# Perceiver network with cross-attention, self-attention, gradient steps and routed experts

A Trainium2 kernel in Tile, and a series of changes to it. Each change is traced through the code, then its result is given.

The kernel keeps eight token tiles of 128 rows in SBUF and passes them through a first cross-attention, a self-attention block, a second cross-attention, a chain of per-tile gradient steps, and a routed expert layer. `Beside` holds two generators, `steps` and `inputs`, and emits their pieces between the matmuls of the second cross-attention and of the experts; tile t of `inputs` waits for `net.stepped`, and tile t of `steps` for `scan.ready`. `inputs` scatters each token's two routed rows to DRAM and counts the rows per expert, from which `blocks` builds tables of 128-row blocks for 7 full, 7 begun and 9 late blocks. SP reads a table with `value_load` and loads weights into four slots, TensorE multiplies into PSUM, ScalarE and VectorE form the gated product, and GpSimd adds results into `out` by indirect DMA. Semaphores and slots are placed automatically, and the experts are written under `tc.manual_schedule()`, which keeps each engine in the order of the code.

## The inputs

The reference program's inputs, by name, type and shape:

~~~text
x: float32 [16, 64, 256]
ctx_768: float32 [16, 1601, 192]
L0_xattn_wq: float32 [256, 256]
L0_xattn_bq: float32 [256]
L0_xattn_wk: float32 [192, 256]
L0_xattn_bk: float32 [256]
L0_xattn_wv: float32 [192, 256]
L0_xattn_bv: float32 [256]
L0_xattn_wo: float32 [256, 256]
L0_xattn_bo: float32 [256]
L0_attn_norm_w: float32 [256]
L0_attn_Wq: float32 [256, 1024]
L0_attn_Wkv: float32 [256, 1024]
L0_attn_Wout: float32 [512, 256]
L0_attn_q_gamma: float32 [16, 64]
L0_attn_k_gamma: float32 [8, 64]
L0_ffn_w1: float32 [256, 1024]
L0_ffn_b1: float32 [1024]
L0_ffn_w2: float32 [1024, 256]
L0_ffn_b2: float32 [256]
L1_xattn_Wq: float32 [256, 512]
L1_xattn_Wk: float32 [192, 512]
L1_xattn_Wv: float32 [192, 512]
L1_xattn_Wo: float32 [512, 256]
L1_xattn_bo: float32 [256]
L1_attn_t_k: float32 [256, 256]
L1_attn_t_v: float32 [256, 256]
L1_attn_t_q: float32 [256, 256]
L1_attn_W1: float32 [64, 256]
L1_attn_b1: float32 [64]
L1_attn_W2: float32 [256, 64]
L1_attn_b2: float32 [256]
L1_ffn_ln_gamma: float32 [256]
L1_ffn_ln_beta: float32 [256]
L1_ffn_router_w: float32 [8, 256]
L1_ffn_gate_up_w: float32 [8, 1536, 256]
L1_ffn_down_w: float32 [8, 256, 768]
L1_ffn_shared_gate_up_w: float32 [512, 256]
L1_ffn_shared_down_w: float32 [256, 256]
~~~

## The kernel

This version passes the check below. Parts that the changes do not touch are left out, as marked.

~~~python
import math
from contextlib import ExitStack
import concourse.bass as bass
import concourse.tile as tile
from concourse import mybir
from concourse._compat import with_exitstack
from concourse.bass_utils import run_bass_kernel_spmd
from concourse.masks import make_identity
F32 = mybir.dt.float32
I32 = mybir.dt.int32
BF16 = mybir.dt.bfloat16
AF = mybir.ActivationFunctionType
ALU = mybir.AluOpType
AX = mybir.AxisListType
PSUM = bass.MemoryType.PSUM
P = 128
B, N, D = 16, 64, 256
NT = B * N // P
S, DC = 1601, 192
DH = DC // 2
NCH = (S + P - 1) // P
SA = 801
SP = NCH * P
HALF = 7 * P
SCORES = [(0, 448), (896, 1249), (448, 896), (1249, 1601)]
PARTS = [(0, 401), (400, 801), (801, 1201), (1201, 1601)]
CHUNKS = [(0, 4), (4, 7), (7, 10), (10, 13)]
NE, FE, FS = 8, 768, 256
WE = 2 * 2 * FE + FE // P * D
CAP = B * N
SPARE = NE * CAP
FULL, BEGUN, LATE = 7, 7, 9
BLOCKS = FULL + BEGUN + LATE
XW = D + 2
LN_EPS = 1e-5
RMS_EPS = 2.0**-23
F32_MAX = 3.4028234663852886e38
C_BQ, C_BK, C_BV, C_NORM, C_B1, C_GAMMA, C_BETA, C_GQ, C_GK, C_END = 0, 2, 4, 6, 8, 16, 18, 20, 28, 32
ERF_P = [
# ... lines 40 to 47 left out
ERF_Q = [
# ... lines 49 to 54 left out
def chunk_rows(k):
    return min(P, S - k * P)
class Perceiver:
    def __init__(self, tc, ctx, a, out):
        self.tc, self.nc, self.a, self.out = tc, tc.nc, a, out
        self.pool = ctx.enter_context(tc.tile_pool(name="resident", bufs=1))
        self.small = ctx.enter_context(tc.tile_pool(name="small", bufs=4))
        self.turn = 0
    def evacuate(self, out, in_):
        self.turn += 1
        if self.turn % 2:
            self.nc.vector.tensor_copy(out, in_)
        else:
            self.nc.scalar.copy(out, in_)
    def load(self, pool, shape, src, tag):
        t = pool.tile(shape, F32, tag=tag, name=tag)
        self.nc.sync.dma_start(t, src)
        return t
    def token_tiles(self):
        return [self.pool.tile([P, D], F32, tag=f"xn{t}", name=f"xn{t}") for t in range(NT)]
    def transposed_tiles(self):
        return [
            self.pool.tile([P, 2, 512], F32, tag=f"xt{h}", name=f"xt{h}") for h in range(2)
        ]
    def inverse_root(self, out, in_):
        self.nc.scalar.activation(in_, in_, AF.Sqrt)
        self.nc.vector.reciprocal(out, in_)
    def add_row(self, t, row):
        self.nc.gpsimd.tensor_tensor(self.x[t], self.x[t], self.rows[:, row, :], ALU.add)
    def accumulate(self, ps, pairs):
        n = len(pairs)
        for i, (lhsT, rhs) in enumerate(pairs):
            self.nc.tensor.matmul(ps, lhsT, rhs, start=i == 0, stop=i == n - 1)
    def start(self):
        nc, a, pool = self.nc, self.a, self.pool
        self.x = [pool.tile([P, D], F32, tag=f"x{t}", name=f"x{t}") for t in range(NT)]
# ... lines 91 to 94 left out
        self.ident = pool.tile([P, P], F32, tag="ident", name="ident")
        make_identity(nc, self.ident)
    def load_x(self, t):
        self.nc.sync.dma_start(self.x[t], self.a["x"][t * P : (t + 1) * P, :])
    def start_later(self):
# ... lines 100 to 103 left out
        self.rows = pool.tile([P, 3, D], F32, tag="rows", name="rows")
# ... lines 105 to 108 left out
    def cross0(self, later, make):
        nc, tc, a = self.nc, self.tc, self.a
        units = 2 * B
        with ExitStack() as ctx:
            sb = ctx.enter_context(tc.tile_pool(name="c0", bufs=2))
            one = ctx.enter_context(tc.tile_pool(name="c0q", bufs=1))
            ps_s = ctx.enter_context(tc.tile_pool(name="c0s", bufs=1, space=PSUM))
            ps_p = ctx.enter_context(tc.tile_pool(name="c0p", bufs=2, space=PSUM))
            pi = one.tile([P, 1], I32, tag="pi", name="pi")
            nc.gpsimd.iota(pi, [[0, 1]], base=0, channel_multiplier=1)
            nc.vector.tensor_scalar(pi, pi, 16, None, ALU.bitwise_and)
            mask = one.tile([P, 2], F32, tag="mask", name="mask")
# ... lines 121 to 123 left out
            ident16 = one.tile([P, P], BF16, tag="ident16", name="ident16")
            nc.vector.tensor_copy(ident16, self.ident)
            ones16 = one.tile([P, P], BF16, tag="ones16", name="ones16")
            nc.gpsimd.memset(ones16, 1.0)
            parts = [one.tile([P, 4, 32], BF16, tag=f"m{i}", name=f"m{i}") for i in range(2)]
            for t in parts:
                nc.gpsimd.memset(t, 0.0)
            kts = [one.tile([P, SP], F32, tag=f"kt{i}", name=f"kt{i}") for i in range(3)]
            for t in kts:
                nc.gpsimd.memset(t[:, S:], 0.0)
            vts = [one.tile([P, NCH, 8, 32], F32, tag=f"vt{i}", name=f"vt{i}") for i in range(2)]
            for t in vts:
                nc.gpsimd.memset(t[:, :, :, 16:], 1.0)
            mv = one.tile([P, NT, 2], F32, tag="mv", name="mv")
            rs = one.tile([P, NT], F32, tag="rs", name="rs")
            q = [one.tile([P, B, P], F32, tag=f"q{c}", name=f"q{c}") for c in range(2)]
            xns, xts = {}, {}
            def moments(t0, t1):
                for t in range(t0, t1):
                    st = self.small.tile([P, 6], F32, tag="st", name="st")
                    nc.vector.bn_stats(st, self.x[t])
                    nc.vector.bn_aggr(mv[:, t, :], st)
                var = self.small.tile([P, NT], F32, tag="var", name="var", bufs=2)[:, t0:t1]
                nc.vector.tensor_scalar(var, mv[:, t0:t1, 1], LN_EPS, None, ALU.add)
                self.inverse_root(rs[:, t0:t1], var)
            def norm(t):
                xns[t] = sb.tile([P, D], F32, tag="xn", name="xn", bufs=1)
                nc.vector.tensor_scalar(
                    xns[t], self.x[t], mv[:, t, 0:1], rs[:, t : t + 1], ALU.subtract, ALU.mult
                )
            def by_width(t):
                ps = ps_p.tile([P, 2, P], F32, tag="tr", name="kv")
                for c in range(2):
                    nc.tensor.transpose(ps[:, c, :], xns[t][:, c * P : (c + 1) * P], self.ident)
                xts[t] = sb.tile([P, 2, P], F32, tag="xt", name="xt", bufs=1)
                self.evacuate(xts[t], ps)
            def queries(t, c):
                ps = ps_p.tile([P, P], F32, tag="tr", name="kv")
# ... lines 162 to 176 left out
            def load(b):
                main = sb.tile([P, SP], F32, tag="ctm0", name="ctm0")
                rest = sb.tile([P, HALF], F32, tag="ctr0", name="ctr0")
                nc.sync.dma_start(main, a["ctx_m"][b])
                nc.sync.dma_start(rest, a["ctx_h"][b])
                cts[b] = main, rest
            def rest_at(row):
                return slice(0, 64) if row < HALF else slice(64, 128), row % HALF
            def keys(u, n):
                (main, rest), c = cts[u // 2], slice(u % 2 * P, (u % 2 + 1) * P)
                parts = SCORES[2 * n : 2 * n + 2]
                made = [ps_p.tile([P, 512], F32, tag="tr", name="kv") for _ in parts]
# ... lines 189 to 208 left out
            def values(u, n):
                (main, rest), c = cts[u // 2], slice(u % 2 * P, (u % 2 + 1) * P)
                groups = CHUNKS[n], CHUNKS[n + 2]
                made = [ps_p.tile([P, 4, P], F32, tag="tr", name="kv") for _ in groups]
# ... lines 213 to 239 left out
            def scores(u, pp, n, later):
                lo, hi = SCORES[n]
                s = ps_s.tile([P, 2, 512], F32, tag="s", name="s")
# ... lines 243 to 252 left out
                if n == 0:
                    mxs[u, pp] = self.small.tile([P, 2, 4], F32, tag="mx", name="mx")
# ... lines 255 to 257 left out
            def maxima(u, pp):
                nm = self.small.tile([P, 2], F32, tag="nm", name="nm")
                nc.vector.tensor_reduce(nm, mxs.pop((u, pp)), AX.X, ALU.max, negate=True)
                to = parts[pp][:, 2 * pp : 2 * pp + 2, :]
                rest = self.small.tile([P, 2], F32, tag="rest", name="rest")
# ... lines 263 to 266 left out
            def maxima_by_row(u, pp):
                if u not in mts:
                    mts[u] = sb.tile([P, P], BF16, tag="mt", name="mt", bufs=3)
                r = slice(64 * pp, 64 * pp + 64)
                ps = ps_s.tile([P, P], BF16, tag="x", name="x")
                nc.tensor.transpose(ps, parts[pp].rearrange("p j r -> p (j r)"), ident16)
                nc.vector.tensor_copy(mts[u][r, :], ps[r, :])
            def weights_fill(u, pp, n):
                lo, hi = CHUNKS[n]
                w = ps_s.tile([P, 2, 4, P], F32, tag="w", name="w")
# ... lines 277 to 298 left out
            def weights_exp(u, pp, n, w):
                lo, hi = CHUNKS[n]
                if (u, n) not in pts:
                    pts[u, n] = sb.tile([P, 4, 4, P], F32, tag="pt", name="pt", bufs=3)
                nc.scalar.activation(
                    pts[u, n][:, 2 * pp : 2 * pp + 2, : hi - lo, :], w[:, :, : hi - lo, :], AF.Exp
                )
            def weigh(u, n):
                if n == 0:
                    os[u] = ps_s.tile([P, P], F32, tag="o", name="o")
# ... lines 309 to 322 left out
                if n == 3:
                    sums[u] = sb.tile([P, P], F32, tag="os", name="os")
                    nc.scalar.copy(sums[u], os.pop(u))
            def finish(u):
                b, c = u // 2, u % 2
                ps = ps_s.tile([P, 4, 32], F32, tag="x", name="x")
                nc.tensor.transpose(ps.rearrange("p j d -> p (j d)"), sums.pop(u), self.ident)
                den = self.small.tile([P, 4], F32, tag="den", name="den")
# ... lines 331 to 341 left out
            def kv(name):
                return ps_p.tile([P, 512], F32, tag="tr", name=name)
            def due(t, first, period=1):
                u, m = divmod(t - first, 8)
                return (u, m) if 0 <= u < units and m % period == 0 else None
# ... lines 347 to 357 left out
                    def fill(t=t, made=made):
                        if d := due(t, 10):
                            u, m = d
                            made.append((u, (m + 1) % 2, m // 2))
                            made.append(weights_fill(*made[0]))
# ... lines 363 to 413 left out
    def cross0_sums(self, t, pool, psum):
# ... lines 415 to 419 left out
        self.ats[t] = pool.tile([P, 2, P], F32, tag="at0", name="at0", bufs=1)
# ... lines 421 to 425 left out
    def cross0_output(self, t, psum):
        m = psum("xo")[:, :D]
        self.accumulate(m, [(self.ats[t][:, k, :], self.wo[:, k, :]) for k in range(2)])
        self.nc.vector.tensor_tensor(self.x[t], m, self.x[t], ALU.add)
    def load_self(self, pool):
# ... lines 431 to 440 left out
        self.vs = [pool.tile([P, 8, 65], F32, tag=f"v{i}", name=f"v{i}") for i in range(2)]
        for t in self.vs:
            nc.gpsimd.memset(t[:, :, 64:], 1.0)
    def load_early(self, pool):
# ... lines 445 to 448 left out
        self.cns = [
            pool.tile([P, NCH, DC + 1], F32, tag=f"cn{i}", name=f"cn{i}", bufs=1) for i in range(2)
# ... lines 451 to 454 left out
    def load_context(self, b):
        nc, a = self.nc, self.a
        main = self.early.tile([P, S], F32, tag="ctm", name="ctm")
        rest = self.early.tile([P, SA], F32, tag="ctr", name="ctr")
# ... lines 459 to 467 left out
    def norm(self, pool, tag, t, scale, bias):
        mv = self.moments(t)
        var = self.small.tile([P, 1], F32, tag="var1", name="var1")
        self.nc.vector.tensor_scalar(var, mv[:, 1:2], scale, bias, ALU.mult, ALU.add)
        xs = pool.tile([P, D], F32, tag=tag, name="xs")
        self.normalized([xs], t, mv, var)
        return xs
    def by_width(self, m, xs, to, copy):
        for c in range(2):
            self.nc.tensor.transpose(
                m[:, c * P : (c + 1) * P], xs[:, c * P : (c + 1) * P], self.ident
            )
        copy(to, m[:, : 2 * P].rearrange("p (c n) -> p c n", c=2))
    def middle(self, make):
        nc, tc = self.nc, self.tc
        H = 8
        with ExitStack() as ctx:
            sb = ctx.enter_context(tc.tile_pool(name="sa", bufs=2, reuse_waits="tile"))
            one = ctx.enter_context(tc.tile_pool(name="sa1", bufs=1, reuse_waits="tile"))
            ps_q = ctx.enter_context(tc.tile_pool(name="saq", bufs=3, space=PSUM, reuse_waits="tile"))
            ps_y = ctx.enter_context(tc.tile_pool(name="say", bufs=1, space=PSUM, reuse_waits="tile"))
            ps_m = ctx.enter_context(tc.tile_pool(name="sam", bufs=4, space=PSUM, reuse_waits="tile"))
            mask = one.tile([P, N], F32, tag="mask", name="mask")
# ... lines 491 to 502 left out
            stack = one.tile([P, N], F32, tag="stack", name="stack")
            nc.vector.tensor_tensor(stack, self.ident[:, :N], self.ident[:, N:], ALU.add)
            gam, gk = (one.tile([P, n], F32, tag=f"gam{n}", name=f"gam{n}") for n in (8, 4))
# ... lines 506 to 511 left out
            def psum(name):
                return ps_m.tile([P, 512], F32, tag="m", name=name)
            def projected(name):
                return ps_q.tile([P, 512], F32, tag="q", name=name)
            feed = FeedForward(
                self, sb, psum, lambda: ps_y.tile([P, D], F32, tag="y", name="y")
            )
            qts, kts, ps, os, ats = ({} for _ in range(5))
            def project(t, n):
                make.project(t, n, psum if n == 3 else projected)
            def turn_keys(t):
# ... lines 523 to 529 left out
                kts[t] = sb.tile([P, 4, P], F32, tag="kt", name="kt", bufs=1)
                nc.scalar.copy(kts[t], m.rearrange("p (m n) -> p m n", m=4))
            def turn_queries(t, n):
                if n == 0:
                    qts[t] = sb.tile([P, 8, P], F32, tag="qt", name="qt", bufs=1)
# ... lines 535 to 547 left out
            def scores(t):
# ... lines 549 to 562 left out
                p = ps[t] = sb.tile([P, 2, 4, 2 * N], F32, tag="p", name="p", bufs=1)
# ... lines 564 to 570 left out
            def attend(t):
# ... lines 572 to 583 left out
                o = os[t] = sb.tile([P, 2, H, 64], F32, tag="o", name="o", bufs=1)
                for i, m in enumerate(made):
                    m = m[:, : 4 * 65].rearrange("p (h d) -> p h d", d=65)
                    den = self.small.tile([P, 4], F32, tag="den", name="den")
# ... lines 588 to 594 left out
            def join(t):
# ... lines 596 to 606 left out
                ats[t] = sb.tile([P, 4, P], F32, tag="at", name="at", bufs=1)
                nc.scalar.copy(ats[t], m.rearrange("p m b n -> p m (b n)"))
            def attention_out(t):
                m = psum("y")[:, :D]
                at = ats.pop(t)
                self.accumulate(m, [(at[:, k, :], self.so[:, k, :]) for k in range(4)])
                nc.vector.tensor_tensor(self.x[t], m, self.x[t], ALU.add)
            def turn1(t):
                make.turn1(t, psum)
            def last_of_cross0(t, n):
                if n == 0:
                    self.cross0_sums(t, sb, psum)
                else:
                    self.cross0_output(t, psum)
            def next_queries(t, lo, hi):
                if lo < 0:
                    self.queries(0, psum)
                for h in range(max(lo, 0), hi):
                    self.queries_by_width(0, h, psum)
            last = NT - 1
            def each(*pieces):
                for f, t, *more in pieces:
                    if 0 <= t < NT and (f, t) not in ((feed.norm2, last), (feed.norm3, last - 1)):
                        f(t, *more)
# ... lines 631 to 670 left out
    def load_cross1(self):
        a, pool = self.a, self.pool
        self.yq = self.load(pool, [P, 2, 512], a["x1_wq"].rearrange("(k p) n -> p k n", p=P), "wa")
        self.yk = self.load(pool, [P, 4, D], a["x1_wkt"].rearrange("(k p) n -> p k n", p=P), "wb")
        self.yv = self.load(
            pool, [DH, 2, 512], a["x1_wv"].rearrange("(k p) n -> p k n", p=DH), "wc"
        )
        self.yo = self.load(pool, [P, 4, D], a["x1_wo"].rearrange("(k p) n -> p k n", p=P), "wd")
    def queries(self, t, psum):
# ... lines 680 to 689 left out
        self.qts[t] = self.early.tile([P, 4, P], F32, tag="qt", name="qt")
        self.evacuate(self.qts[t], m)
    def queries_by_width(self, t, h, psum):
        if h == 0:
            self.qws[t] = self.early.tile([P, 2, 2, 8, N], F32, tag="qw", name="qw")
# ... lines 695 to 712 left out
    def cross1(self, ps_m, scan, early):
        nc, tc, a = self.nc, self.tc, self.a
        units = 4 * B
        with ExitStack() as ctx:
            sb = ctx.enter_context(tc.tile_pool(name="c1", bufs=2, reuse_waits="tile"))
            ps_s = ctx.enter_context(tc.tile_pool(name="c1s", bufs=2, space=PSUM, reuse_waits="tile"))
            ps_w = ctx.enter_context(tc.tile_pool(name="c1w", bufs=2, space=PSUM, reuse_waits="tile"))
            cts, cns, qws = self.cts, self.cns, self.qws
            ss, ps, pts, us, uts, ats = ({} for _ in range(6))
            def turned(name):
                return ps_m.tile([P, 512], F32, tag="tr", name=name)
            feed = FeedForward(
# ... lines 725 to 727 left out
                lambda: ps_m.tile([P, D], F32, tag="tr", name="y"),
                ("at", "at", "pt", "p"),
            ).rest()
            def queries_of(v, i):
                b, j = divmod(v, 4)
                return qws[b // 2][:, i, b % 2, 2 * j : 2 * j + 2, :].rearrange("p e q -> p (e q)")
            def scores_main(v):
                ss[v] = [ps_s.tile([P, 2, 512], F32, tag="s", name=f"s{n}") for n in range(2)]
# ... lines 736 to 754 left out
            def weights(v):
                s0, s1 = ss.pop(v)
                mx = self.small.tile([P, 2], F32, tag="mx", name="mx")
                nc.vector.tensor_reduce(mx[:, 0:1], s0[:, :, :401], AX.XY, ALU.max)
                nc.vector.tensor_reduce(mx[:, 1:2], s1[:, :, :400], AX.XY, ALU.max)
                nm = self.small.tile([P, 1], F32, tag="nm", name="nm")
                nc.vector.tensor_reduce(nm, mx, AX.X, ALU.max, negate=True)
                p = ps[v] = sb.tile([P, S], F32, tag="p", name="p")
# ... lines 763 to 767 left out
            def transposed(v, n):
                if n == 0:
                    pts[v] = sb.tile([P, NCH, P], F32, tag="pt", name="pt")
                ks = range(4 * n, min(4 * n + 4, NCH))
                w = chunk_rows(ks[0])
                t = ps_w.tile([P, 4, P], F32, tag="w", name="w")
# ... lines 774 to 779 left out
            def weigh(v):
                pt, cn = pts.pop(v), cns[v // 4 % 2]
                u = ps_w.tile([P, DC + 1], F32, tag="w", name="u")
# ... lines 783 to 789 left out
                den = self.small.tile([P, 1], F32, tag="den1", name="den1")
                nc.vector.reciprocal(den, u[:, DC:])
                us[v] = sb.tile([P, DC], F32, tag="us", name="us")
                nc.vector.tensor_scalar(us[v], u[:, :DC], den, None, ALU.mult)
            def sums_by_width(v):
                b, j = divmod(v, 4)
                if v % 8 == 0:
                    uts[b // 2] = self.early.tile([DH, 2, 8, 2, N], F32, tag="ut", name="ut")
                m = ps_m.tile([DH, 2, P], F32, tag="tr", name="m")
# ... lines 799 to 805 left out
            def values(t):
                m = ps_m.tile([P, 4, P], F32, tag="tr", name="m")
# ... lines 808 to 818 left out
                ats[t] = sb.tile([P, 4, P], F32, tag="at", name="at")
                self.evacuate(ats[t], m)
            def output(t):
                m = ps_m.tile([P, D], F32, tag="tr", name="m")
                self.accumulate(m, [(ats[t][:, k, :], self.yo[:, k, :]) for k in range(4)])
                nc.vector.tensor_tensor(self.x[t], m, self.x[t], ALU.add)
                scan.ready = t + 1
            def place(long=False):
                if next(feed, False) is False:
                    scan.go_on(long=long)
# ... lines 829 to 868 left out
    def load_steps(self, pool):
        a = self.a
        self.tkr = pool.tile([P, 2, 2 * D], F32, tag="tkr", name="tkr")
# ... lines 872 to 877 left out
        self.b1 = pool.tile([P, N], F32, tag="t_b1", name="t_b1")
# ... lines 879 to 882 left out
    def steps(self, one, sb, ps_m):
        nc = self.nc
        rate = -0.001 * 2.0 / (N * D)
        ones = one.tile([P, P], F32, tag="ones", name="ones")
        nc.gpsimd.memset(ones, 1.0)
        hs, outs = (
            [one.tile([P, N + 1], F32, tag=f"{n}{i}", name=f"{n}{i}") for i in range(2)]
# ... lines 890 to 894 left out
        def psum(name):
            return ps_m.tile([P, 512], F32, tag="tr", name=name)
        for t in range(NT):
            yield t + 1, False, "norm"
            mv = self.moments(t)
            var = self.small.tile([P, 1], F32, tag="var1", name="var1")
            nc.vector.tensor_scalar(var, mv[:, 1:2], LN_EPS, None, ALU.add)
            xs = sb.tile([P, D], F32, tag="xs", name="xs")
# ... lines 903 to 907 left out
            xst = sb.tile([P, 2, P], F32, tag="xst", name="xst")
# ... lines 909 to 912 left out
            zr = sb.tile([P, 2, D], F32, tag="zr", name="zr")
# ... lines 914 to 922 left out
            qt = sb.tile([P, 2, P], F32, tag="qtt", name="qtt")
# ... lines 924 to 931 left out
            zrt = sb.tile([P, 4, P], F32, tag="zrt", name="zrt")
            nc.scalar.copy(zrt, m)
            pre = sb.tile([P, N], F32, tag="pre", name="pre")
            w2ts = []
            for i in range(2):
# ... lines 937 to 940 left out
                act = sb.tile([P, N], F32, tag="act", name="act")
                nc.vector.tensor_tensor(act[r], m[r, :N], b1[r], ALU.add)
                pdf = sb.tile([P, N], F32, tag="pdf", name="pdf")
# ... lines 944 to 955 left out
                ht = sb.tile([N + 1, N], F32, tag="ht", name="ht")
# ... lines 957 to 968 left out
                et = sb.tile([P, 2, N], F32, tag="et", name="et")
# ... lines 970 to 972 left out
                e = sb.tile([P, D], F32, tag="e", name="e")
# ... lines 974 to 977 left out
                da = sb.tile([P, N], F32, tag="da", name="da")
# ... lines 979 to 1000 left out
                new = sb.tile([P, 2, N], F32, tag="w1t", name="w1t")
# ... lines 1002 to 1005 left out
                new = sb.tile([P, N], F32, tag="b1", name="b1")
                nc.vector.scalar_tensor_tensor(new, mb[:, :N], rate, b1, ALU.mult, ALU.add)
                b1 = new
                new = sb.tile([P, 2, N], F32, tag="w2", name="w2")
# ... lines 1010 to 1018 left out
                new = sb.tile([N + 1, D], F32, tag="w2t", name="w2t", bufs=4)
# ... lines 1020 to 1035 left out
            hot = sb.tile([N + 1, P], F32, tag="hot", name="hot")
# ... lines 1037 to 1042 left out
            nc.vector.tensor_tensor(self.x[t], m[:, :D], self.x[t], ALU.add)
            self.stepped = t + 1
    def inputs(self, one, sb, ps_m, router, rows):
        nc = self.nc
        xt = self.xt
        before = one.tile([P, P], F32, tag="before", name="before")
# ... lines 1049 to 1052 left out
        number = self.counted(one, "number", [[0, 1]], 1)
        first = self.counted(one, "first", [[CAP, NE]], 0)
        ones = one.tile([P, P], F32, tag="ones1", name="ones1")
        nc.gpsimd.memset(ones, 1.0)
        self.num = self.counted(one, "num", [[1, NE]], 0, -NE)
        self.count = None
        self.taken = one.tile([P, NE], F32, tag="taken", name="taken")
        nc.gpsimd.memset(self.taken, 0.0)
        def psum(name):
            return ps_m.tile([P, 512], F32, tag="tr", name=name)
        for t in range(NT):
            yield t + 1, False, "norm"
            mv = self.moments(t)
            var = self.small.tile([P, 1], F32, tag="var1", name="var1")
# ... lines 1067 to 1069 left out
            row = [sb.tile([P, XW], F32, tag=f"row{i}", name=f"row{i}") for i in range(2)]
# ... lines 1071 to 1082 left out
            yield t + 1, True
            m = psum("lg")
            self.accumulate(
                m[:, :NE], [(xt[t // 4][:, k, tok], router[:, k, :]) for k in range(2)]
            )
            hots, both = self.gates(sb, m[:, :NE], [i[:, D + 1 :] for i in row])
            yield t + 1, False
            m = psum("rank")
            self.accumulate(m[:, :NE], [(before, both), (ones, self.taken)])
            at = sb.tile([P, NE], F32, tag="at", name="at")
            nc.vector.tensor_tensor(at, m[:, :NE], first, ALU.add)
            pos = sb.tile([P, 2], F32, tag="pos", name="pos")
            for i in range(2):
# ... lines 1096 to 1098 left out
            for i in range(2):
                to = sb.tile([P, 1], I32, tag=f"to{i}", name=f"to{i}")
# ... lines 1101 to 1103 left out
                )
            nc.vector.tensor_tensor(self.taken, self.taken, both, ALU.add)
            if t >= NT - 2:
                yield t + 1, False
                m = psum("count")
                nc.tensor.matmul(m[:, :NE], ones, self.taken, start=True, stop=True)
                self.count = one.tile([P, NE], F32, tag=f"count{t}", name="count")
                nc.vector.tensor_copy(self.count, m[:, :NE])
    def moments(self, t):
        st = self.small.tile([P, 6], F32, tag="st", name="st")
        self.nc.vector.bn_stats(st, self.x[t])
        mv = self.small.tile([P, 2], F32, tag="mv1", name="mv1")
        self.nc.vector.bn_aggr(mv, st)
        return mv
    def normalized(self, to, t, mv, var):
        rs = self.small.tile([P, 1], F32, tag="rs1", name="rs1")
        self.inverse_root(rs, var)
        for xs in to:
            self.nc.vector.tensor_scalar(xs, self.x[t], mv[:, 0:1], rs, ALU.subtract, ALU.mult)
    def counted(self, pool, name, pattern, by, base=0):
        shape = [P] + [n for _, n in pattern]
        i = pool.tile(shape, I32, tag=f"{name}i", name=f"{name}i")
        self.nc.gpsimd.iota(i, pattern, base=base, channel_multiplier=by)
        f = pool.tile(shape, F32, tag=name, name=name)
        self.nc.vector.tensor_copy(f, i)
        return f
    def scaled(self, to, ps):
        for c in range(2):
            self.nc.vector.tensor_scalar(
                to[:, c, :],
                ps[:, c * P : (c + 1) * P],
                self.cols[:, C_GAMMA + c : C_GAMMA + c + 1],
                self.cols[:, C_BETA + c : C_BETA + c + 1],
                ALU.mult,
                ALU.add,
            )
    def normal_cdf(self, sb, act, r):
        nc = self.nc
        x, x2, p, q = (sb.tile([P, N], F32, tag=f"erf{n}", name=f"erf{n}")[r] for n in range(4))
        nc.vector.tensor_scalar(x, act[r], math.sqrt(0.5), 4.0, ALU.mult, ALU.min)
        nc.vector.tensor_scalar(x, x, -4.0, None, ALU.max)
        nc.vector.tensor_tensor(x2, x, x, ALU.mult)
        nc.vector.tensor_scalar(q, x2, ERF_Q[0], None, ALU.mult)
# ... lines 1147 to 1158 left out
    def mark_rows(self, one, rows):
        nc = self.nc
        none = one.tile([P, XW], F32, tag="none", name="none")
# ... lines 1162 to 1168 left out
    def begun(self, one, count, full=False):
        shape = [P, NE, NE]
        steps = self.counted(one, "steps", [[P, NE]], 0, P if full else 0)
        more = one.tile(shape, F32, tag="more", name="more")
        self.nc.vector.tensor_tensor(
            more,
            count.unsqueeze(2).to_broadcast(shape),
            steps.unsqueeze(1).to_broadcast(shape),
            ALU.is_ge if full else ALU.is_gt,
        )
        n = one.tile([P, NE], F32, tag="begun", name="begun", bufs=3)
        self.nc.vector.tensor_reduce(n, more, AX.X, ALU.add)
        return n
    def blocks(self, one, name, n, there, first=None):
        nc = self.nc
        def tile_of(tag, shape, dtype=F32, **more):
            return one.tile(shape, dtype, tag=tag, name=tag, **more)
        ends = there
        for d in (1, 2, 4):
            new = tile_of(f"ends{d}", [P, NE])
            nc.vector.tensor_copy(new[:, :d], ends[:, :d])
            nc.vector.tensor_tensor(new[:, d:], ends[:, d:], ends[:, :-d], ALU.add)
            ends = new
        yield
        shape = [P, n, NE]
        block = self.counted(one, f"block{n}", [[1, n]], 0)
        done = tile_of(f"done{n}", shape)
        nc.vector.tensor_tensor(
            done,
            ends.unsqueeze(1).to_broadcast(shape),
            block.unsqueeze(2).to_broadcast(shape),
            ALU.is_le,
        )
        e, at = tile_of("blocke", [P, n]), tile_of("blockat", [P, n])
        nc.vector.tensor_reduce(e, done, AX.X, ALU.add)
        back = there
        if first is not None:
            back = tile_of("back", [P, NE])
            nc.vector.tensor_tensor(back, there, first, ALU.add)
            nc.vector.tensor_tensor(back[:, :-1], back[:, :-1], first[:, 1:], ALU.subtract)
        nc.vector.tensor_tensor(done, done, back.unsqueeze(1).to_broadcast(shape), ALU.mult)
        nc.vector.tensor_reduce(at, done, AX.X, ALU.add)
        yield
# ... lines 1212 to 1216 left out
        both = tile_of(f"table_{name}", [P, 2, n], I32)
        nc.vector.tensor_scalar(both[:, 0, :], at, float(SPARE), None, ALU.min)
        nc.vector.tensor_scalar(both[:, 1, :], e, float(NE - 1), None, ALU.min)
        taken = tile_of(f"taken{name}", [P, NE])
        nc.vector.tensor_tensor(taken, there, ends, ALU.subtract)
        nc.vector.scalar_tensor_tensor(taken, taken, float(n), there, ALU.add, ALU.min)
        nc.vector.tensor_scalar(taken, taken, 0.0, None, ALU.max)
        yield both, taken
    def first_blocks(self, one):
        nc, count0 = self.nc, self.count
        there = self.begun(one, count0, full=True)
        for made in self.blocks(one, "full", FULL, there):
            pass
        full, taken = made
        yield full
        there = self.begun(one, count0)
        nc.vector.tensor_tensor(there, there, taken, ALU.subtract)
        yield
        for made in self.blocks(one, "more", BEGUN, there, taken):
            yield
        begun, more = made
        self.worked = one.tile([P, NE], F32, tag="worked", name="worked")
        nc.vector.tensor_tensor(self.worked, taken, more, ALU.add)
        yield begun
    def last_blocks(self, one):
        there = self.begun(one, self.count)
        self.nc.vector.tensor_tensor(there, there, self.worked, ALU.subtract)
        yield
        for made in self.blocks(one, "late", LATE, there, self.worked):
            yield
        yield made[0]
    def gated(self, out, gate, up, sg):
        nc = self.nc
        nc.scalar.activation(sg, gate, AF.Tanh, scale=0.5)
        nc.vector.scalar_tensor_tensor(sg, sg, 1.0, gate, ALU.add, ALU.mult)
        nc.vector.scalar_tensor_tensor(out, sg, 0.5, up, ALU.mult, ALU.mult)
    def experts(self, shared, rows, scan):
        nc, tc, xt, a = self.nc, self.tc, self.xt, self.a
        with ExitStack() as ctx:
            sb = ctx.enter_context(tc.tile_pool(name="mo", bufs=2))
            weights = ctx.enter_context(tc.tile_pool(name="wm", bufs=4))
            one = ctx.enter_context(tc.tile_pool(name="mo1", bufs=1))
            ps_g = ctx.enter_context(tc.tile_pool(name="mog", bufs=4, space=PSUM))
            ps_y = ctx.enter_context(tc.tile_pool(name="moy", bufs=2, space=PSUM))
            ps_m = self.ps_m
            ws, xs, xst, hids = {}, {}, {}, {}
            def shared_part(t0, t1):
                n = (t1 - t0) * P
                tok = slice(t0 % 4 * P, t0 % 4 * P + n)
                gu = shared[:, : 4 * FS].rearrange("p (k n) -> p k n", k=2)
                dn = shared[:, 4 * FS :].rearrange("p (k n) -> p k n", n=D)
                hid = sb.tile([P, 2, 512], F32, tag="hids", name="hids")[:, :, :n]
                for i in range(2):
                    parts = []
                    for lo in (i * P, FS + i * P):
                        ps = ps_g.tile([P, 512], F32, tag="g", name="g")[:, :n]
                        self.accumulate(
                            ps,
                            [(gu[:, k, lo : lo + P], xt[t0 // 4][:, k, tok]) for k in range(2)],
                        )
                        parts.append(ps)
                        scan.beside()
                    sg = sb.tile([P, 512], F32, tag="sgs", name="sgs")[:, :n]
                    self.gated(hid[:, i, :], parts[0], parts[1], sg)
                for t in range(t0, t1):
                    y = ps_y.tile([P, D], F32, tag="y", name="y")
                    at = slice((t - t0) * P, (t - t0 + 1) * P)
                    self.accumulate(y, [(hid[:, k, at], dn[:, k, :]) for k in range(2)])
                    nc.vector.tensor_tensor(self.x[t], y, self.x[t], ALU.add)
                    nc.sync.dma_start(self.out[t * P : (t + 1) * P, :], self.x[t])
                    scan.beside()
            def load_weights(j, e):
                ws[j] = weights.tile([P, WE], F32, tag="w", name="w")
                nc.sync.dma_start(ws[j], e)
            def load_rows(j, src):
                xs[j] = sb.tile([P, XW], F32, tag="xs", name="xs", bufs=4)
                nc.sync.dma_start(xs[j], src)
            def turn(j):
                m = ps_m.tile([P, 512], F32, tag="tr", name="xst")
# ... lines 1296 to 1299 left out
                xst[j] = sb.tile([P, 2, P], F32, tag="xst", name="xst")
                self.scaled(xst[j], m)
            def hidden(j):
                gu = ws[j][:, : 4 * FE].rearrange("p (k n) -> p k n", k=2)
                hids[j] = sb.tile([P, 6, P], F32, tag="hid", name="hid")
                for i in range(3):
                    ps = ps_g.tile([P, 4, P], F32, tag="g", name="g")
# ... lines 1307 to 1312 left out
                    sg = sb.tile([P, 2, P], F32, tag="sg", name="sg")
                    self.gated(hids[j][:, 2 * i : 2 * i + 2, :], ps[:, :2, :], ps[:, 2:, :], sg)
                    scan.beside()
            def output(j):
                dn = ws[j][:, 4 * FE :].rearrange("p (k n) -> p k n", n=D)
                ps = ps_y.tile([P, D], F32, tag="y", name="y")
                self.accumulate(ps, [(hids[j][:, k, :], dn[:, k, :]) for k in range(6)])
                y = sb.tile([P, D], F32, tag="ys", name="ys")
                nc.vector.tensor_scalar(y, ps, xs[j][:, D + 1 :], None, ALU.mult)
                to = sb.tile([P, 1], I32, tag="to", name="to")
                nc.vector.tensor_copy(to, xs[j][:, D : D + 1])
                nc.gpsimd.indirect_dma_start(
                    self.out, bass.IndirectOffsetOnAxis(to, 0), y, None, compute_op=ALU.add
                )
            tables, starts = {}, {}
            def read(j):
# ... lines 1329 to 1334 left out
                starts[j] = nc.sync.value_load(table[0:1, 0, n : n + 1], min_val=0, max_val=SPARE)
                e = nc.sync.value_load(table[0:1, 1, n : n + 1], min_val=0, max_val=NE - 1)
                load_weights(j, a["m_w"][bass.ds(e, 1)].rearrange("o p n -> (o p) n"))
            def load(j):
                load_rows(j, rows[bass.ds(starts[j], P), :])
            with tc.manual_schedule():
                scan.inputs_first = True
                shared_part(0, 4)
                shared_part(4, 6)
                scan.counted()
                scan.inputs_first = False
                parts = self.first_blocks(one)
                tables["full"] = next(parts)
                for j in range(4):
                    read(j)
# ... lines 1350 to 1352 left out
                for j in range(FULL):
                    hidden(j)
                    if j + 1 < FULL:
                        turn(j + 1)
                    scan.beside()
                    if j:
                        output(j - 1)
                        scan.beside()
                    made = next(parts, None)
                    if made is not None:
                        tables["begun"] = made
                    if j and j + 3 < BLOCKS:
                        read(j + 3)
                        if j + 3 < FULL:
                            load(j + 3)
                scan.finish()
                for j in range(FULL, FULL + 3):
                    load(j)
# ... lines 1371 to 1374 left out
                turn(FULL)
                parts = self.last_blocks(one)
                for j in range(FULL, BLOCKS):
                    hidden(j)
                    made = next(parts, None)
                    if made is not None:
                        tables["late"] = made
# ... lines 1382 to 1389 left out
    def gates(self, sb, logits, to):
        nc = self.nc
        num = self.num
        def wide(name):
            return sb.tile([P, NE], F32, tag=name, name=name)
        def narrow(name):
            return sb.tile([P, 1], F32, tag=name, name=name)
        def largest(i, of):
            top, first, hot = narrow(f"top{i}"), narrow(f"first{i}"), wide(f"hot{i}")
            nc.vector.tensor_reduce(top, of, AX.X, ALU.max)
            nc.vector.scalar_tensor_tensor(hot, of, top, num, ALU.is_equal, ALU.mult)
            nc.vector.tensor_reduce(first, hot, AX.X, ALU.min)
            nc.vector.tensor_scalar(hot, num, first, None, ALU.is_equal)
            return top, hot
# ... lines 1404 to 1421 left out
class Projections:
    def __init__(self, net, pool):
        self.net, self.nc, self.pool = net, net.nc, pool
        self.x1, self.xts, self.made, self.ssqs, self.qks = ({} for _ in range(5))
    def norm1(self, t):
        self.x1[t] = self.net.norm(self.pool, "xs1", t, 1.0 + RMS_EPS, RMS_EPS * LN_EPS)
    def turn1(self, t, psum):
        self.xts[t] = self.pool.tile([P, 2, P], F32, tag="xt1", name="xt1")
        self.net.by_width(psum("t"), self.x1.pop(t), self.xts[t], self.nc.vector.tensor_copy)
    def project(self, t, n, psum, keep=True):
# ... lines 1432 to 1439 left out
        sq = self.pool.tile([P, 8, 64], F32, tag="sqr", name="sqr")
        nc.scalar.activation(sq, m, AF.Square)
        if t not in self.ssqs:
            self.ssqs[t] = net.small.tile([P, 24], F32, tag="ssq", name="ssq", bufs=2)
            self.qks[t] = self.pool.tile([P, 3, 8, 64], F32, tag="qk", name="qk")
# ... lines 1445 to 1450 left out
    def inverse_norms(self, t):
        ssq = self.ssqs[t]
        self.nc.scalar.activation(ssq, ssq, AF.Sqrt)
        self.nc.vector.tensor_scalar(ssq, ssq, 1e-12, None, ALU.max)
        self.nc.vector.reciprocal(ssq, ssq)
    def over_norm(self, t, n):
        self.nc.vector.tensor_tensor(
            self.qks[t][:, n],
            self.made.pop((t, n)),
            self.ssqs[t][:, 8 * n : 8 * n + 8].unsqueeze(2).to_broadcast([P, 8, 64]),
            ALU.mult,
        )
class FeedForward:
    def __init__(self, net, pool, psum, psum_y, tags=("xs2", "xt2", "hid", "xs3")):
        self.net, self.nc, self.pool, self.psum, self.psum_y = net, net.nc, pool, psum, psum_y
        self.tags = tags
        self.x2, self.xts, self.hids, self.ys, self.x3 = ({} for _ in range(5))
    def norm2(self, t):
        self.x2[t] = self.net.norm(self.pool, self.tags[0], t, 1.0, LN_EPS)
        self.net.add_row(t, 1)
    def turn2(self, t):
        self.xts[t] = self.pool.tile([P, 2, P], F32, tag=self.tags[1], name="xt2")
        self.net.by_width(self.psum("t"), self.x2.pop(t), self.xts[t], self.nc.scalar.copy)
    def hidden(self, t, n):
        nc, net = self.nc, self.net
        if n == 0:
            self.hids[t] = self.pool.tile([P, 8, P], F32, tag=self.tags[2], name="hid")
# ... lines 1478 to 1505 left out
    def norm3(self, t):
        self.x3[t] = self.net.norm(self.pool, self.tags[3], t, 1.0, LN_EPS)
        self.net.add_row(t, 2)
    def turn3(self, t):
        tok = slice(t % 4 * P, (t % 4 + 1) * P)
        to = self.net.xt[t // 4][:, :, tok]
        self.net.by_width(self.psum("t"), self.x3.pop(t), to, self.nc.vector.tensor_copy)
    def rest(self):
        t = NT - 1
        self.norm2(t)
        self.norm3(t - 1)
# ... lines 1517 to 1529 left out
class Beside:
    def __init__(self, net, steps, inputs):
        self.net, self.ready = net, 0
        net.stepped = 0
        self.lists = [steps, inputs]
        self.needs = [next(i) for i in self.lists]
        self.skip = [0, 0]
        self.inputs_first = False
    def go_on(self, long=False, behind=(2, 0)):
        there = self.ready, self.net.stepped
        free = [
            n
            for n in range(2)
            if not self.skip[n]
            and self.needs[n]
            and self.needs[n][0] <= there[n]
            and (long or not self.needs[n][1])
        ]
        self.skip = [max(n - 1, 0) for n in self.skip]
        if free:
            n = min(free, key=lambda n: (not self.needs[n][1], n))
            if self.inputs_first:
                n = max(free)
            chain = self.needs[n][1:]
            self.skip[n] = behind[0] if chain[0] else behind[1] if chain[1:] else 0
            self.needs[n] = next(self.lists[n], None)
    def beside(self):
        self.go_on(long=True, behind=(1, 1))
    def counted(self):
        while self.net.count is None:
            self.beside()
    def finish(self):
        while any(self.needs):
            self.beside()
@with_exitstack
def perceiver_kernel(ctx: ExitStack, tc: tile.TileContext, a: dict, out: bass.AP):
    net = Perceiver(tc, ctx, a, out)
    net.start()
    dram = ctx.enter_context(tc.tile_pool(name="rows", bufs=1, space=bass.MemoryType.DRAM))
    rows = dram.tile([SPARE + P, XW], F32, tag="rows", name="rows")
    with tc.tile_pool(name="w0", bufs=1) as weights, tc.tile_pool(name="w1", bufs=2) as pool:
# ... lines 1571 to 1573 left out
        net.load_early(early.enter_context(tc.tile_pool(name="early", bufs=2, side="right")))
# ... lines 1575 to 1577 left out
    one = ctx.enter_context(tc.tile_pool(name="st1", bufs=1))
    sb = ctx.enter_context(tc.tile_pool(name="st", bufs=2))
    ps_m = ctx.enter_context(tc.tile_pool(name="tr", bufs=2, space=PSUM, reuse_waits="tile"))
# ... lines 1581 to 1583 left out
    shared = net.load(one, [P, 6 * FS], a["m_sw"], "sw")
    scan = Beside(net, net.steps(one, sb, ps_m), net.inputs(one, sb, ps_m, router, rows))
    net.cross1(ps_m, scan, lambda: net.mark_rows(one, rows))
    early.close()
    net.experts(shared, rows, scan)
def layout(i):
    import numpy as np
    def columns(name):
        return i[name].reshape(-1, P).T
    def expert(gu, dn):
        parts = [
            w.transpose(0, 2, 1).reshape(len(w), -1, P, w.shape[1]).transpose(0, 2, 1, 3)
            for w in (gu, dn)
        ]
        return np.concatenate([w.reshape(len(w), P, -1) for w in parts], axis=2)
# ... lines 1599 to 1650 left out
def kernel(**inputs):
# ... lines 1652 to 1655 left out
    a = {
        k: nc.dram_tensor(f"in_{k}", v.shape, mybir.dt.from_np(v.dtype), kind="ExternalInput").ap()
        for k, v in arrays.items()
    }
    out = nc.dram_tensor("out", (B * N + P, D), F32, kind="ExternalOutput").ap()
# ... lines 1661 to 1665 left out
~~~

## The check

Each version is built for the chip and then run in the instruction-level simulator with its race detector on. The run must end, and the outputs must be finite and agree with the reference within bounds. A version can fail by a data race (a PSUM bank conflict among them), a semaphore race, a deadlock, NaN or inf, wrong values, a read of memory that it has not written, or a refusal by the build. The simulator fills memory that was never written with NaN and refuses most reads of bytes that still belong to an earlier tile. Tile gives a tile its slot at its first write; tiles of one tag take their slots in the order in which the code first writes them, while other ready work may be reordered; a deadlock over slots is found when the kernel is built.

## Change 1, to the kernel above

~~~diff
--- before.py
+++ after.py
@@ -895,7 +895,7 @@
         def psum(name):
             return ps_m.tile([P, 512], F32, tag="tr", name=name)
         for t in range(NT):
-            yield t + 1, False, "norm"
+            yield t + 1, False
             mv = self.moments(t)
             var = self.small.tile([P, 1], F32, tag="var1", name="var1")
             nc.vector.tensor_scalar(var, mv[:, 1:2], LN_EPS, None, ALU.add)
@@ -1061,7 +1061,7 @@
         def psum(name):
             return ps_m.tile([P, 512], F32, tag="tr", name=name)
         for t in range(NT):
-            yield t + 1, False, "norm"
+            yield t + 1, False
             mv = self.moments(t)
             var = self.small.tile([P, 1], F32, tag="var1", name="var1")
             nc.vector.tensor_scalar(
@@ -1080,6 +1080,7 @@
                     m[:, c * P : (c + 1) * P], row[0][:, c * P : (c + 1) * P], self.ident
                 )
             self.scaled(xt[t // 4][:, :, tok], m)
+            self.turned = t + 1
             yield t + 1, True
             m = psum("lg")
             self.accumulate(
@@ -1214,7 +1215,7 @@
             nc.vector.tensor_scalar(at, at, first[:, 0:1], None, ALU.add)
         nc.vector.tensor_scalar(at, at, float(P), None, ALU.mult)
         nc.vector.scalar_tensor_tensor(at, e, float(CAP), at, ALU.mult, ALU.add)
-        both = tile_of(f"table_{name}", [P, 2, n], I32)
+        both = tile_of(name, [P, 2, n], I32)
         nc.vector.tensor_scalar(both[:, 0, :], at, float(SPARE), None, ALU.min)
         nc.vector.tensor_scalar(both[:, 1, :], e, float(NE - 1), None, ALU.min)
         taken = tile_of(f"taken{name}", [P, NE])
@@ -1338,11 +1339,9 @@
             def load(j):
                 load_rows(j, rows[bass.ds(starts[j], P), :])
             with tc.manual_schedule():
-                scan.inputs_first = True
                 shared_part(0, 4)
                 shared_part(4, 6)
                 scan.counted()
-                scan.inputs_first = False
                 parts = self.first_blocks(one)
                 tables["full"] = next(parts)
                 for j in range(4):
@@ -1530,12 +1529,11 @@
 class Beside:
     def __init__(self, net, steps, inputs):
         self.net, self.ready = net, 0
-        net.stepped = 0
+        net.stepped = net.turned = 0
         self.lists = [steps, inputs]
         self.needs = [next(i) for i in self.lists]
         self.skip = [0, 0]
-        self.inputs_first = False
-    def go_on(self, long=False, behind=(2, 0)):
+    def go_on(self, long=False, behind=2):
         there = self.ready, self.net.stepped
         free = [
             n
@@ -1548,13 +1546,10 @@
         self.skip = [max(n - 1, 0) for n in self.skip]
         if free:
             n = min(free, key=lambda n: (not self.needs[n][1], n))
-            if self.inputs_first:
-                n = max(free)
-            chain = self.needs[n][1:]
-            self.skip[n] = behind[0] if chain[0] else behind[1] if chain[1:] else 0
+            self.skip[n] = behind if self.needs[n][1] else 0
             self.needs[n] = next(self.lists[n], None)
     def beside(self):
-        self.go_on(long=True, behind=(1, 1))
+        self.go_on(long=True, behind=1)
     def counted(self):
         while self.net.count is None:
             self.beside()
~~~

The change drops the "norm" marks, `inputs_first` and the second `behind` value from the order in which `Beside` emits work, records `self.turned`, and tags each block table with `name` instead of `table_{name}`. Two things are to be checked: whether every `xt` column that `shared_part` reads is written by `inputs` earlier in the code, and whether each table keeps its slot until its last `value_load`.

`place` calls `scan.go_on(long=long)`, whose default gave a "norm" piece a skip of 0 and gives 0 now. The first `accumulate` of `shared_part(0, 4)` stands before any `scan.beside()`, so its columns are ordered as before. For later columns a changed order would show in the run, which needs a finished build.

`blocks` gets the names "full", "more" and "late", so the `begun` table is now a tile of tag `more` in pool `one`, whose single slot `begun` also uses. The table serves blocks 7 to 13. On pass `j = FULL`, `next(parts)` enters `last_blocks`, where VectorE's write of a new `more` waits for the table's last `value_load`, for block 13.

On SP that load stands behind `load_weights` of block 12; the Trainium skill's "DMA: Bandwidth & Descriptors" has the issuing sequencer do the waiting. With four `w` slots, block 12 needs block 8's. `output(8)` must first read `ws[8]` with `hids[8]`, which `gated` makes on VectorE behind the waiting write. The circle closes.

Verdict: it deadlocks.

Result: the version deadlocked.

~~~text
DeadlockException: Deadlock detected!
Tile w_20275 (needed by I-20276, InstDMACopy from kernel.py::1291) is waiting for a slot of tag 'w' (without tag= or offset=, a tile's tag is its name) of pool 'wm' (bufs=4); all of that tag's slots are held by w_19903, w_19983, w_20057, w_20097.
Tile more_20177 (needed by I-20178, InstTensorTensor from kernel.py::1174) is waiting for a slot of tag 'more' (without tag= or offset=, a tile's tag is its name) of pool 'mo1' (bufs=1); all of that tag's slots are held by more_19794.
If the tiles on a line above must be live at the same time, raise bufs= for their tag or give some of them another tag.
  line 1656, in kernel: with tile.TileContext(nc) as tc:
~~~

## Change 2, to the kernel above

This one passes the check and is taken as given; some later changes start from it.

~~~diff
--- before.py
+++ after.py
@@ -895,7 +895,7 @@
         def psum(name):
             return ps_m.tile([P, 512], F32, tag="tr", name=name)
         for t in range(NT):
-            yield t + 1, False, "norm"
+            yield t + 1, False
             mv = self.moments(t)
             var = self.small.tile([P, 1], F32, tag="var1", name="var1")
             nc.vector.tensor_scalar(var, mv[:, 1:2], LN_EPS, None, ALU.add)
@@ -1061,7 +1061,7 @@
         def psum(name):
             return ps_m.tile([P, 512], F32, tag="tr", name=name)
         for t in range(NT):
-            yield t + 1, False, "norm"
+            yield t + 1, False
             mv = self.moments(t)
             var = self.small.tile([P, 1], F32, tag="var1", name="var1")
             nc.vector.tensor_scalar(
@@ -1080,6 +1080,7 @@
                     m[:, c * P : (c + 1) * P], row[0][:, c * P : (c + 1) * P], self.ident
                 )
             self.scaled(xt[t // 4][:, :, tok], m)
+            self.turned = t + 1
             yield t + 1, True
             m = psum("lg")
             self.accumulate(
@@ -1169,7 +1170,7 @@
     def begun(self, one, count, full=False):
         shape = [P, NE, NE]
         steps = self.counted(one, "steps", [[P, NE]], 0, P if full else 0)
-        more = one.tile(shape, F32, tag="more", name="more")
+        more = one.tile(shape, F32, tag="more", name="more", bufs=3)
         self.nc.vector.tensor_tensor(
             more,
             count.unsqueeze(2).to_broadcast(shape),
@@ -1338,11 +1339,9 @@
             def load(j):
                 load_rows(j, rows[bass.ds(starts[j], P), :])
             with tc.manual_schedule():
-                scan.inputs_first = True
                 shared_part(0, 4)
                 shared_part(4, 6)
                 scan.counted()
-                scan.inputs_first = False
                 parts = self.first_blocks(one)
                 tables["full"] = next(parts)
                 for j in range(4):
@@ -1530,12 +1529,11 @@
 class Beside:
     def __init__(self, net, steps, inputs):
         self.net, self.ready = net, 0
-        net.stepped = 0
+        net.stepped = net.turned = 0
         self.lists = [steps, inputs]
         self.needs = [next(i) for i in self.lists]
         self.skip = [0, 0]
-        self.inputs_first = False
-    def go_on(self, long=False, behind=(2, 0)):
+    def go_on(self, long=False, behind=2):
         there = self.ready, self.net.stepped
         free = [
             n
@@ -1548,13 +1546,10 @@
         self.skip = [max(n - 1, 0) for n in self.skip]
         if free:
             n = min(free, key=lambda n: (not self.needs[n][1], n))
-            if self.inputs_first:
-                n = max(free)
-            chain = self.needs[n][1:]
-            self.skip[n] = behind[0] if chain[0] else behind[1] if chain[1:] else 0
+            self.skip[n] = behind if self.needs[n][1] else 0
             self.needs[n] = next(self.lists[n], None)
     def beside(self):
-        self.go_on(long=True, behind=(1, 1))
+        self.go_on(long=True, behind=1)
     def counted(self):
         while self.net.count is None:
             self.beside()
~~~

## Change 3, on top of change 2

~~~diff
--- before.py
+++ after.py
@@ -1170,7 +1170,7 @@
     def begun(self, one, count, full=False):
         shape = [P, NE, NE]
         steps = self.counted(one, "steps", [[P, NE]], 0, P if full else 0)
-        more = one.tile(shape, F32, tag="more", name="more", bufs=3)
+        more = one.tile(shape, F32, tag="more", name="more")
         self.nc.vector.tensor_tensor(
             more,
             count.unsqueeze(2).to_broadcast(shape),
@@ -1312,8 +1312,8 @@
                             [(gu[:, k, lo : lo + P], xst[j][:, k, :]) for k in range(2)],
                         )
                     sg = sb.tile([P, 2, P], F32, tag="sg", name="sg")
-                    self.gated(hids[j][:, 2 * i : 2 * i + 2, :], ps[:, :2, :], ps[:, 2:, :], sg)
-                    scan.beside()
+                    nc.scalar.activation(sg, ps[:, :2, :], AF.Silu)
+                    nc.vector.tensor_tensor(hids[j][:, 2 * i : 2 * i + 2, :], ps[:, 2:, :], sg, ALU.mult)
             def output(j):
                 dn = ws[j][:, 4 * FE :].rearrange("p (k n) -> p k n", n=D)
                 ps = ps_y.tile([P, D], F32, tag="y", name="y")
~~~

The change returns tag `more` to one buffer, and in the experts' `hidden` replaces `gated` with a `Silu` activation and one multiply, without the `scan.beside()` that followed. Two things are to be checked: whether `AF.Silu` builds, runs and gives the values of `gated` within bounds, and whether all work left in `scan` is emitted before the `begun` blocks' rows are loaded.

`gated` takes tanh of half the gate, adds 1, multiplies by the gate, then by 0.5 and `up`. Since (1 + tanh(g/2))/2 is the sigmoid of g, this is g times sigmoid(g) times `up`, which is Silu times `up`. The Trainium skill's "ScalarE: Activation LUTs" lists `Silu` and says a compiler pass loads the table an activation needs. The multiply has one PSUM input, `ps[:, 2:, :]`, beside `sg` in SBUF, and three passes of `i` fill all six slices of `hids[j]`.

The dropped calls are three per block, all after `scan.counted()`. The loop over `FULL` keeps 7 + 6 = 13 calls, and then `scan.finish()` calls `beside` `while any(self.needs)`. It stands before `for j in range(FULL, FULL + 3):`, so both lists are empty before a begun block's rows are loaded.

Each `more` tile is read only by the `tensor_reduce` that follows its write on VectorE, and the tables have tags of their own, so one slot serves.

Verdict: it passes the check.

Result: the version passed the check.

## Change 4, on top of change 2

~~~diff
--- before.py
+++ after.py
@@ -1170,7 +1170,7 @@
     def begun(self, one, count, full=False):
         shape = [P, NE, NE]
         steps = self.counted(one, "steps", [[P, NE]], 0, P if full else 0)
-        more = one.tile(shape, F32, tag="more", name="more", bufs=3)
+        more = one.tile(shape, F32, tag="more", name="more")
         self.nc.vector.tensor_tensor(
             more,
             count.unsqueeze(2).to_broadcast(shape),
@@ -1278,7 +1278,8 @@
                         parts.append(ps)
                         scan.beside()
                     sg = sb.tile([P, 512], F32, tag="sgs", name="sgs")[:, :n]
-                    self.gated(hid[:, i, :], parts[0], parts[1], sg)
+                    nc.scalar.activation(sg, parts[0], AF.Silu)
+                    nc.vector.tensor_tensor(hid[:, i, :], parts[1], sg, ALU.mult)
                 for t in range(t0, t1):
                     y = ps_y.tile([P, D], F32, tag="y", name="y")
                     at = slice((t - t0) * P, (t - t0 + 1) * P)
~~~

The change returns tag `more` to one buffer, and in `shared_part` replaces the call of `gated` with a `Silu` activation into `sg` and one multiply into `hid`. Two things are to be checked: whether the readers of each `more` tile finish without waiting on the next tile of that tag, and whether `AF.Silu` builds, runs and gives the values of `gated` within bounds.

`begun` runs three times, twice in `first_blocks` and once in `last_blocks`. Each time VectorE writes `more` with `tensor_tensor` and reads it in the `tensor_reduce` that follows, the tile's only reader. That reduce writes `n` under tag `begun` with `bufs=3`, one slot per call, so it never waits for an older `n`. The block tables are tagged `table_full`, `table_more` and `table_late`, so no long-lived tile shares the slot. For its slot the next write of `more` waits only for a reduce that stands ahead of it on the same engine.

`gated` formed 0.5 · (tanh(g/2) + 1) · g · `up`, and (tanh(g/2) + 1)/2 is the sigmoid, so the product is Silu of g times `up`. The Trainium skill's "ScalarE: Activation LUTs" lists `Silu` and has the compiler place the table load. The multiply reads `parts[1]` from PSUM and `sg` from SBUF, which is one PSUM input. All three operands are `n` columns wide, and each pass of `i` fills one half of `hid`. Every `scan.beside()` stays, so the order of emission is kept.

Verdict: it passes the check.

Result: the version passed the check.

## Change 5, to the kernel above

~~~diff
--- before.py
+++ after.py
@@ -1103,12 +1103,11 @@
                     rows, bass.IndirectOffsetOnAxis(to, 0), row[i], None
                 )
             nc.vector.tensor_tensor(self.taken, self.taken, both, ALU.add)
-            if t >= NT - 2:
-                yield t + 1, False
-                m = psum("count")
-                nc.tensor.matmul(m[:, :NE], ones, self.taken, start=True, stop=True)
-                self.count = one.tile([P, NE], F32, tag=f"count{t}", name="count")
-                nc.vector.tensor_copy(self.count, m[:, :NE])
+        yield NT, False
+        m = psum("count")
+        nc.tensor.matmul(m[:, :NE], ones, self.taken, start=True, stop=True)
+        self.count = one.tile([P, NE], F32, tag="count", name="count")
+        nc.vector.tensor_copy(self.count, m[:, :NE])
     def moments(self, t):
         st = self.small.tile([P, 6], F32, tag="st", name="st")
         self.nc.vector.bn_stats(st, self.x[t])
~~~

The change computes `self.count` once, after the loop over all token tiles in `inputs`, instead of after each of the last two tiles. Two things are to be checked: whether `Beside.counted` can reach that assignment with what `steps` and `inputs` still need, and whether the `full`, `begun` and `late` tables built from that one count cover every routed row exactly once.

After the loop `inputs` yields `NT, False`, which needs `net.stepped` of 8. `steps` sets that at t = 7, and `counted` calls `beside`, which advances both lists, so the assignment is reached. The count then holds 2048 rows; eight experts start at most (2048 + 8 · 127)/128 blocks, so 23, which is `BLOCKS`. `taken` and `worked` move the tables past each other, and each block is listed once.

What decides is the order of writes to `self.out`. `shared_part` stores `self.x[t]` there by plain DMA, while `output` adds with `compute_op=ALU.add`. Tile 7's part reads columns of `xt[1]` that, with the old count, were sure to be emitted only once `scan.finish()` had run, so its store belongs behind that line. `output(0)` to `output(5)` stand ahead of it.

The old first count ended at tile 6, so full blocks held no row of tile 7. Now those in the table hold some wherever one ends among an expert's rows of that tile. Their sums reach rows 896 to 1023 first, and the store overwrites them.

Verdict: it gives wrong values.

Result: the version gave wrong values.

~~~text
output 0 (16, 64, 256): relative error 3.103e-02 (under 2e-2 is asked for); farthest at (15, 7, 119): 3.099961042404175 for 4.529720306396484
~~~
